# A change to a kernel

A Trainium2 kernel in raw Bass. Each change is traced through the code before it is run; then its result is given, and at the end why.

## The inputs

From the reference program:

~~~python
kernel_name = 'mk_xattn_ffn_d2_seqx_r4_2155e6'
~~~

The reference program's inputs, by name, type and shape:

~~~text
x: float32 [8, 256, 256]
ctx_1024: float32 [8, 256, 256]
mask_Bx1x1xS2_ff0: float32 [8, 1, 1, 256]
L0_xattn_cq_w: float32 [256, 256]
L0_xattn_cq_b: float32 [256]
L0_xattn_ck_w: float32 [256, 256]
L0_xattn_ck_b: float32 [256]
L0_xattn_cv_w: float32 [256, 256]
L0_xattn_cv_b: float32 [256]
L0_xattn_co_w: float32 [256, 256]
L0_xattn_co_b: float32 [256]
L0_xattn_co_g: float32 [256]
L0_xattn_co_be: float32 [256]
L0_xattn_sq_w: float32 [256, 256]
L0_xattn_sq_b: float32 [256]
L0_xattn_sk_w: float32 [256, 256]
L0_xattn_sk_b: float32 [256]
L0_xattn_sv_w: float32 [256, 256]
L0_xattn_sv_b: float32 [256]
L0_xattn_so_w: float32 [256, 256]
L0_xattn_so_b: float32 [256]
L0_xattn_so_g: float32 [256]
L0_xattn_so_be: float32 [256]
L0_xattn_fi_w: float32 [256, 1024]
L0_xattn_fi_b: float32 [1024]
L0_xattn_fo_w: float32 [1024, 256]
L0_xattn_fo_b: float32 [256]
L0_xattn_fo_g: float32 [256]
L0_xattn_fo_be: float32 [256]
L0_ffn_router_w: float32 [8, 256]
L0_ffn_router_b: float32 [8]
L0_ffn_experts_inter: float32 [7, 256, 1024]
L0_ffn_experts_out: float32 [7, 1024, 256]
L1_xattn_W_q: float32 [256, 256]
L1_xattn_b_q: float32 [256]
L1_xattn_W_k: float32 [256, 256]
L1_xattn_b_k: float32 [256]
L1_xattn_W_v: float32 [256, 256]
L1_xattn_b_v: float32 [256]
L1_xattn_W_o: float32 [256, 256]
L1_xattn_b_o: float32 [256]
L1_ffn_w_router: float32 [256]
L1_ffn_W1: float32 [256, 1024]
L1_ffn_b1: float32 [1024]
L1_ffn_W2: float32 [1024, 256]
L1_ffn_b2: float32 [256]
~~~

## The kernel

This version passes the check below. Parts that the changes do not touch are left out, as marked.

~~~python
from contextlib import ExitStack
import concourse.bass as bass
import numpy as np
from concourse import mybir
F32 = mybir.dt.float32
F32R = mybir.dt.float32r
U32 = mybir.dt.uint32
ACT = mybir.ActivationFunctionType
ALU = mybir.AluOpType
AX = mybir.AxisListType
P = 128
B, S, D, H = 8, 256, 256, 16
DH = D // H
NT = B * S // P
TB = S // P
# ... lines 16 to 19 left out
NE = 7
CAP = B * S // 8
# ... lines 22 to 27 left out
NA = 2 * B
NSET = 3
STEP, F_STEP, E_STEP, M_STEP = 8, 13, 7, 5
T_F0 = STEP * (NA + 1) + 3.5
T_E0 = T_F0 + F_STEP * (B - 1) + 54
T_C0 = T_E0 + E_STEP * NE + 24
T_M0 = T_C0 + STEP * (B - 1) + 18.5
(R_CV, R_CO, R_CG, R_CBE, R_SV, R_SO, R_SG, R_SBE, R_FO, R_FG, R_FBE) = range(11)
(R_LV, R_LO, R_B2, R_RT) = range(4)
SEMS = '''x_ld0 x_ld1 w_ld0 w_ld1 w_ld2 w_ld3 wraw_ld0 wraw_ld1 w_lo_s rowsF_ld rowsC_ld small_ld rowsA_ld mw_ld mask_in mask_out mask_zero zero_out
    ctx_ld ctx_hi_s x_ld2 x_ld3 mask_ld0 mask_ld1 mask_ld2 stk_k0 stk_k1 stk_k2 stk_q0 stk_q1 stk_q2 stk_m0 stk_m1 stk_m2
    ident_s zeros_s init_d init_p vext_s cols_s mask_s w0_hi w0_lo xbe_s consts_s
    xn_var xn_ready h_ready ctx_ready hT_ps hT_hi_s hT_ready q_ps q_hi_s q_split k_ps k_hi_s k_split v_ps v_ready
    s_ps s_max mT_ps m_row st_ps exp_done pv_ps o_ev oT_ps o_norm aT_ps aT_hi_s aT_ready op_ps res_s ln_var resb_ready
# ... lines 42 to 48 stand in the diff
        self.eng, self.sem, self.n = eng, sem, 0
    def __call__(self, ins):
        self.n += 1
        ins.then_inc(self.sem, 1)
        self.eng.wait_ge(self.sem, self.n)
def side_by_side(*programs):
    waiting = [(next(p), n, p) for n, p in enumerate(programs)]
    while waiting:
        step, n, p = min(waiting, key=lambda w: w[:2])
        waiting.remove((step, n, p))
        try:
            waiting.append((next(p), n, p))
        except StopIteration:
            pass
def build(nc, x, ctxT, mask, wA, colA, rowA, fi, fo, fib, rw, rb, ein, eout, wC, colC, rowC, w1, w2, b1, out):
    moe_in = nc.dram_tensor("moe_in", [NE * CAP, D], F32, kind="Internal").ap()
    moe_out = nc.dram_tensor("moe_out", [NE * CAP + 1, D], F32, kind="Internal").ap()
# ... lines 66 to 73 left out
    with scope[0] as root:
        ps = root.enter_context(nc.psum_tensor("ps", [P, 8 * 512], F32))
        S_PS, T_PS, PV_PS = ps[:, 0:1024], ps[:, 1024:2048], ps[:, 2048:2560]
        G = [ps[:, 2560 + 512 * i:3072 + 512 * i] for i in range(3)]
        xres = sb("xres", [P, NT, D])
# ... lines 79 to 95 left out
        mv = [sb(f"mv{i}", [P, TB, 2]) for i in range(2)]
        var = [sb(f"var{i}", [P, TB]) for i in range(2)]
        rstd = [sb(f"rstd{i}", [P, TB]) for i in range(2)]
# ... lines 99 to 114 left out
        wsel = sb("wsel", [P, NT, 2])
# ... lines 116 to 139 left out
        _, gat = overlay([("fill_g", [P, 14336])] + [("gat", [P, 4, TB, 2, D])])
# ... lines 141 to 149 left out
        sm = {k: sem(k) for k in SEMS}
# ... lines 151 to 173 left out
        def hb(n):
            return hres[:, TB * (n % B):TB * (n % B) + TB, :]
        def xb(n):
            return xres[:, TB * (n % B):TB * (n % B) + TB, :]
        def used(n):
            return n // NSET + 1
        ITEMS = range(3 * B)
# ... lines 181 to 187 left out
        def start_of(n):
            return STEP * n if n < NA else T_C0 + STEP * (n - NA)
# ... lines 190 to 200 left out
        def kv_start(n):
            return T_E0 + (n - NA + 5) * E_STEP if n in (NA, NA + 1) else start_of(n)
# ... lines 203 to 212 left out
        T_CHUNK = [6 + 9 * i for i in range(8)] + [STEP * B + 30 + 9 * i for i in range(4)] + [T_E0 + 5 + 3 * i for i in range(4)]
# ... lines 214 to 234 left out
        E_USE = [E_BUF[:e].count(E_BUF[e]) for e in range(NE)]
        def expert_start(e):
            return T_E0 + E_STEP * e
# ... lines 238 to 249 left out
        RT = dict(wts=0, rank=128, rmask=256, tmp=384, valid=512, slotx=640, gt=768, eq=1024, pick=1280, part=1344)
        with nc.Block() as block:
            @block.sync
            def _(sp):
                def setup():
                    yield -100
                    sp.dma_start(xres[:, 0:TB, :], x_t[:, 0:TB, :]).then_inc(sm["x_ld0"], 16)
# ... lines 257 to 261 left out
                    sp.dma_start(xres[:, TB:2 * TB, :], x_t[:, TB:2 * TB, :]).then_inc(sm["x_ld1"], 16)
# ... lines 263 to 265 left out
                    sp.dma_start(xres[:, 2 * TB:4 * TB, :], x_t[:, 2 * TB:4 * TB, :]).then_inc(sm["x_ld2"], 16)
                    yield -6.4
                    sp.dma_start(xres[:, 4 * TB:NT, :], x_t[:, 4 * TB:NT, :]).then_inc(sm["x_ld3"], 16)
# ... lines 269 to 275 left out
                    for i in range(NE * CAP // P):
                        yield 28 + 4 * i
                        sp.dma_start(moe_in[i * P:(i + 1) * P, :], zeros[:]).then_inc(sm["zero_out"], 16)
                    sp.dma_start(moe_out[NE * CAP:NE * CAP + 1, :], zeros[0:1, :]).then_inc(sm["zero_out"], 16)
# ... lines 280 to 285 left out
                    yield T_E0 + 2
# ... lines 287 to 297 left out
                def context(n):
                    yield kv_start(n) - 20 if n else -99
# ... lines 300 to 311 left out
                def stack_k(n):
                    j = n % NSET
                    yield kv_start(n) - 6.7 if n else -9
                    if n >= NA + NSET or NSET <= n < NA:
                        sp.wait_ge(sm["st_ps"], HG * (n - NSET + 1))
                    elif n >= NA:
                        sp.wait_ge(sm["kst_one"], n - NA + 1)
                    elif n:
# ... lines 320 to 332 left out
                def stack_q(n):
# ... lines 334 to 338 left out
                    elif n >= NA:
                        sp.wait_ge(sm["kst_one"], n - NA + 1)
                    elif n:
# ... lines 342 to 350 left out
                def expert_weights(e):
                    yield (T_F0 + 2, T_F0 + 10, ffn_start(7) + 13, ffn_start(7) + 27, *(expert_start(k) + 7.5 for k in (0, 1, 4)))[e]
                    if e == 0:
                        sp.wait_ge(sm["st_ps"], HG * NA)
                    elif e == 1:
                        sp.wait_ge(sm["op_ps"], NA)
                    elif e < 4:
# ... lines 358 to 363 left out
                def expert_tokens(e):
                    yield expert_start(e) - (4 if e < 2 else 8)
# ... lines 366 to 370 left out
                    sp.dma_start(XE[e % 2][:], moe_in[e * CAP:(e + 1) * CAP, :].rearrange("(t p) d -> p t d", p=P)).then_inc(sm[f"xe_ld{e % 2}"], 16)
                def expert_store(e):
                    yield expert_start(e) + 7.8
                    sp.wait_ge(sm["y_ready"], e + 1)
                    sp.dma_start(moe_out[e * CAP:(e + 1) * CAP, :].rearrange("(t p) d -> p t d", p=P), YE[e % 2].rearrange("p (t d) -> p t d", t=TB)).then_inc(sm[f"st_y{e % 2}"], 16)
                def store(i):
                    yield mod_start(i) + 7
                    sp.wait_ge(sm["x_out"], i + 1)
                    sp.dma_start(out_t[:, TB * i:TB * (i + 1), :], xb(i)).then_inc(sm["st_out"], 16)
                side_by_side(setup(), weights(), *(context(n) for n in ITEMS if layer(n) != SELF),
                             *(stack_k(n) for n in ITEMS), *(stack_q(n) for n in ITEMS),
                             *(expert_weights(e) for e in range(NE)), *(expert_tokens(e) for e in range(NE)), *(expert_store(e) for e in range(NE)),
                             *(store(i) for i in range(B)))
                sp.wait_ge(sm["st_out"], 16 * B)
                sp.wait_ge(sm["zero_out"], 16 * (NE * CAP // P + 1))
            @block.tensor
            def _(pe):
                def source(n):
# ... lines 389 to 400 stand in the diff
                    if layer(n) == SELF:
                        pe.wait_ge(sm["h_ready"], n - B + 1)
                    else:
                        pe.wait_ge(sm["xn_ready"], n + 1 if n < B else n - B + 1)
                    pe_transpose(pe, G[0], hb(n)).then_inc(sm["hT_ps"], 1)
                    yield t0 - 10.8
                    pe.wait_ge(sm["hT_ready"], n + 1)
                    if n == 0:
                        pe.wait_ge(sm["w0_lo"], 2)
                    elif n == B:
                        pe.wait_ge(sm["w_lo_s"], 4)
# ... lines 412 to 418 stand in the diff
                        pe.wait_ge(sm["q_split"], n + 1)
                    if layer(n) != SELF:
                        pe.wait_ge(sm["ctx_ready"], n + 1 if n < B else n - B + 1)
                    if n == 0:
                        pe.wait_ge(sm["w0_lo"], 1)
                    elif n == NA:
# ... lines 425 to 429 left out
                    elif n == NA:
                        pe.wait_ge(sm["xT_s"], 5)
                    elif n == NA + 1:
                        pe.wait_ge(sm["xT_s"], NE - 1)
                        pe.wait_ge(sm["v_ready"], n)
                    elif r <= 3:
                        pe.wait_ge(sm["v_ready"], n)
                    pe_project(pe, G[1], W[layer(n)][2], source(n)).then_inc(sm["v_ps"], 1)
                def attention(n):
                    j, t0, last_item = n % NSET, start_of(n), end_of(n)
                    for p in range(HG):
# ... lines 441 to 446 left out
                        if n == NA and p == 0:
                            pe.wait_ge(sm["erelu"], 2 * NE)
                        elif n != first_of(n) or p == HG:
                            pe.wait_ge(sm["s_max"], HG * n + p)
                        elif p >= 2:
# ... lines 452 to 461 left out
                    if n == NA:
                        pe.wait_ge(sm["y_ready"], NE)
                    elif n:
# ... lines 465 to 468 left out
                    for p in range(HG):
# ... lines 470 to 480 left out
                        if p in (2, 4, 7):
                            yield from pv(n, p // 3)
                    yield from pv(n, 3)
# ... lines 484 to 501 left out
                def pv(n, u):
# ... lines 503 to 508 left out
                    elif u == (3 if lead(n) else 2):
# ... lines 510 to 520 left out
                def ffn(f):
# ... lines 522 to 527 left out
                    pe_transpose(pe, G[0], hb(f)).then_inc(sm["fT_ps"], 1)
                    for i, pair in enumerate((S_PS, T_PS)):
# ... lines 530 to 534 left out
                        elif i == 0:
# ... lines 536 to 564 left out
                    pe_transpose(pe, G[1], hb(f)).then_inc(sm["lT_ps"], 1)
# ... lines 566 to 587 left out
                def expert(e):
                    t0, (win, wout), xT = expert_start(e), e_weights(e), XT[e % 2]
# ... lines 590 to 594 left out
                    elif e >= 5:
# ... lines 596 to 613 left out
                    for t in range(TB):
                        for k in range(KF):
                            yield t0 + 3.4 + 1.7 * t
                            if t == 0 and k % 4 == 0:
# ... lines 618 to 622 left out
                                elif k == 0:
# ... lines 624 to 627 left out
                def mod(i):
                    t0 = mod_start(i)
                    yield t0 - 6
                    pe.wait_ge(sm["spread_s"], i + 1)
                    if i:
                        pe.wait_ge(sm["onehot"], i)
# ... lines 634 to 637 left out
                    last.then_inc(sm["srow_ps"], 1)
                    yield t0 - 3
                    pe.wait_ge(sm["onehot"], i + 1)
                    if i:
                        pe.wait_ge(sm["selT_s"], i)
                    else:
                        pe.wait_ge(sm["s_max"], HG * 3 * B)
                    for k in range(KD):
                        for t in range(TB):
                            last = pe.matmul(S_PS[:, k * P:(k + 1) * P], hb(i)[:, t, k * P:(k + 1) * P], oh[:, t, :], start=(t == 0), stop=(t == TB - 1))
                    last.then_inc(sm["sel_ps"], 1)
                    if i:
                        pe.wait_ge(sm["ohT_s"], i)
                    for t in range(TB):
                        last = pe.transpose(S_PS[:, 512 + t * P:512 + (t + 1) * P], oh[:, t, :], ident[:])
                    last.then_inc(sm["ohT_ps"], 1)
                    yield t0
                    pe.wait_ge(sm["selT_s"], i + 1)
# ... lines 656 to 676 left out
                    pe.wait_ge(sm["ohT_s"], i + 1)
# ... lines 678 to 680 left out
                side_by_side(*(queries(n) for n in ITEMS), *(keys_values(n) for n in ITEMS), *(attention(n) for n in ITEMS),
                             *(ffn(f) for f in range(B)), *(route(g) for g in range(len(GROUPS))), *(expert(e) for e in range(NE)),
                             *(mod(i) for i in range(B)))
            @block.scalar
            def _(act):
                def setup():
                    yield -100
                    act.dma_start(mrow, mask).then_inc(sm["mask_in"], 16)
                    yield -96
                    act.wait_ge(sm["ctx_ld"], 16)
                    act.activation(c_hi[0][:], ctx_raw[:], ACT.Copy).then_inc(sm["ctx_hi_s"], 1)
                    for i, at in ((1, -95), (0, -94), (2, -11), (3, -3)):
                        yield at
                        act.wait_ge(sm[f"w_ld{i}"], 16)
                        act.activation(w0_hi[:, i], w0_raw[i], ACT.Copy, scale=QSCALE if i == 0 else 1.0).then_inc(sm["w0_hi"], 1)
                def mask_rows():
                    yield -93
                    act.wait_ge(sm["mask_s"], 1)
                    for c in range(2):
                        act.dma_start(mask_dram[0:B, c], mhl[:, c, :].bitcast(F32).unsqueeze(1).to_broadcast([B, HG, S])).then_inc(sm["mask_out"], 16)
                    yield -20
                    act.wait_ge(sm["zeros_s"], 1)
                    act.dma_start(mask_dram[B], zeros[0:2, :].unsqueeze(1).to_broadcast([2, HG, S])).then_inc(sm["mask_zero"], 16)
                def high(n, which, at):
                    part, col, bank = (q_parts, 2 * layer(n), G[0]) if which == "q" else (k_parts, 2 * layer(n) + 1, k_bank(n))
                    yield at
                    if n == 0 and which == "k":
                        act.wait_ge(sm["cols_s"], 35)
                    if n == NA and which == "k":
                        act.wait_ge(sm["rt_idx"], len(GROUPS))
                    act.wait_ge(sm[f"{which}_ps"], n + 1)
                    if n:
                        act.wait_ge(sm[f"stk_{which}{(n - 1) % NSET}"], 96 * used(n - 1))
                    for m in range(KD):
                        last = act.activation(part[:, 0, m, :], bank[:, m * S:(m + 1) * S], ACT.Identity, bias=cols[:, col, m:m + 1])
                    last.then_inc(sm[f"{which}_hi_s"], 1)
                def queries(n):
                    t0 = start_of(n)
                    yield t0 - 12.95
                    act.wait_ge(sm["hT_ps"], n + 1)
                    if n:
                        act.wait_ge(sm["v_ps"], n)
                    act.activation(flat(hT_hi[:]), G[0], ACT.Copy).then_inc(sm["hT_hi_s"], 1)
                    yield from high(n, "q", t0 - 10.1)
                def attention(n):
                    t0 = start_of(n)
                    yield t0 + (7.97 if lead(n) else 8.5)
                    t0 -= lead(n)
                    act.wait_ge(sm["mT_ps"], n + 1)
                    if n:
                        act.wait_ge(sm[f"stk_m{(n - 1) % NSET}"], 32 * used(n - 1))
                    act.activation(m_hi[:], PV_PS[0:H, 0:S], ACT.Copy).then_inc(sm["m_row"], 1)
                    for p in range(HG):
                        yield t0 + 10.6 + p
                        act.wait_ge(sm["st_ps"], HG * n + p + 1)
                        if n == NA and p < 4:
                            act.wait_ge(sm["efc2_ps"], NE)
                        if HG * n + p >= 4:
                            act.wait_ge(sm["pv_ps"], (HG * n + p - 4) // 2 + 1)
                        act.activation(probs[p % 4][:].rearrange("p i t s -> p (i t s)"), T_PS, ACT.Exp).then_inc(sm["exp_done"], 1)
                        if p in (2, 4, 7):
                            yield from evacuate(n, p // 3)
                    yield from evacuate(n, 3)
                    yield start_of(n) + 22.9
                    act.wait_ge(sm["aT_ps"], n + 1)
                    act.activation(flat(aT_hi[:]), G[1], ACT.Copy).then_inc(sm["aT_hi_s"], 1)
# ... lines 747 to 783 left out
                def expert(e):
                    t0, hidden = expert_start(e), e_hidden(e)
# ... lines 786 to 790 left out
                    for i, pair in enumerate((S_PS, T_PS)):
# ... lines 792 to 795 left out
                        elif e:
                            act.wait_ge(sm["hid_ready"], 2 * B)
                        act.activation(hidden[i], pair, ACT.Relu).then_inc(sm["erelu"], 1)
                def mod(i):
                    t0 = mod_start(i)
                    yield t0 - 5.5
                    act.wait_ge(sm["score_s"], i + 1)
                    act.activation(sig[:, i], score[:, i], ACT.Tanh, scale=0.5).then_inc(sm["sig_t"], 1)
                    yield t0 - 2
                    act.wait_ge(sm["sel_ps"], i + 1)
                    if i:
                        act.wait_ge(sm["mfc1_ps"], 2 * i)
                    act.activation(selT[:].rearrange("p k s -> p (k s)"), S_PS[:, 0:KD * P], ACT.Copy).then_inc(sm["selT_s"], 1)
                    yield t0 + 0.7
                    act.wait_ge(sm["ohT_ps"], i + 1)
                    if i:
                        act.wait_ge(sm["upd_ps"], i)
                    act.activation(ohT[:].rearrange("p t s -> p (t s)"), S_PS[:, 512:512 + TB * P], ACT.Copy).then_inc(sm["ohT_s"], 1)
                    for m in range(KF):
                        yield t0 + 1 + 0.4 * m
                        act.wait_ge(sm["mfc1_ps"], 2 * i + m // 4 + 1)
# ... lines 817 to 823 stand in the diff
            def _(gp):
                ch = Chain(gp, sm["pchain"])
                def setup():
                    yield -100
                    gp.memset(half[:], -0.5).then_inc(sm["ident_s"], 1)
# ... lines 829 to 840 left out
                    gp.wait_ge(sm["zero_out"], 16 * (NE * CAP // P + 1))
# ... lines 842 to 851 left out
                    gp.iota(ebase[:], pattern=[[CAP, 8]], base=-1 - NE * CAP, channel_multiplier=0,
                            allow_small_or_imprecise_dtypes=True).then_inc(sm["consts_s"], 1)
                    yield T_C0 + 20
# ... lines 855 to 859 left out
                def weights():
                    for i in range(NCHUNK):
# ... lines 862 to 869 left out
                        if scale != 1.0:
                            ch(gp.tensor_scalar(raw, raw, scale, None, ALU.mult))
                        ch(gp.tensor_copy(hi, raw))
                        gp.tensor_tensor(lo, raw, hi.bitcast(F32), ALU.subtract).then_inc(sm["w_lo_s"], 1)
                def context(n):
                    yield kv_start(n) - 15
# ... lines 876 to 879 left out
                    elif n != NA + 1 and n >= 2:
                        gp.wait_ge(sm["v_ps"], n - 1)
                    ch(gp.tensor_copy(c_hi[i][:], ctx_raw[:]))
                    gp.tensor_tensor(c_lo[i][:], ctx_raw[:], c_hi[i][:].bitcast(F32), ALU.subtract).then_inc(sm["ctx_ready"], 1)
                def power(i, done=None):
                    last = gp.tensor_tensor(rstd[i][:], var[i][:], half[:], ALU.pow)
                    if done is None:
                        ch(last)
                    else:
                        last.then_inc(done, 1)
                def normed(dst, src, i):
                    for t in range(TB):
                        last = gp.tensor_scalar(dst[:, t, :], src[:, t, :], mv[i][:, t, 0:1], rstd[i][:, t:t + 1], ALU.subtract, ALU.mult)
                    return last
                def affine(dst, src, g, be):
                    ch(gp.tensor_tensor(src, src, rows[:, g, :].unsqueeze(1).to_broadcast([P, TB, D]), ALU.mult))
                    return gp.tensor_tensor(dst, src, rows[:, be, :].unsqueeze(1).to_broadcast([P, TB, D]), ALU.add)
                def add_row(dst, row):
                    return gp.tensor_tensor(dst, dst, rows[:, row, :].unsqueeze(1).to_broadcast([P, TB, D]), ALU.add)
                def attention(n):
                    a, t0 = layer(n), start_of(n)
# ... lines 901 to 909 stand in the diff
                        if n == NA:
                            gp.wait_ge(sm["rowsC_ld"], 16)
                        add_row(xb(n), R_SV + R_LO).then_inc(sm["resb_ready"], 1)
                    else:
                        if n == 0:
                            gp.wait_ge(sm["rowsA_ld"], 16)
                        elif n == B:
                            gp.wait_ge(sm["small_ld"], 80)
                        gp.wait_ge(sm["hT_ps"], n + 1)
                        add_row(hb(n), R_SO if a else R_CO).then_inc(sm["resb_ready"], 1)
                    yield t0 + (29.8 if n < end_of(n) - 2 else 26.4)
                    if n == 0:
                        gp.wait_ge(sm["small_ld"], 80)
                    gp.wait_ge(sm["ln_var"], n + 1)
                    power(1)
                    if a == SECOND:
                        normed(hb(n), xb(n), 1).then_inc(sm["h_ready"], 1)
                        gp.wait_ge(sm["h_ready"], n + 1)
                        gp.tensor_tensor(xb(n), xb(n), hb(n), ALU.add).then_inc(sm["xh_s"], 1)
                    else:
                        ch(normed(res, res, 1))
                        affine(hb(n), res[:], R_SG if a else R_CG, R_SBE if a else R_CBE).then_inc(sm["h_ready"], 1)
                def ffn(f):
# ... lines 933 to 937 left out
                    add_row(hb(f), R_CO).then_inc(sm["resb_ready"], 1)
                    yield t0 + 2
                    add_row(xb(f), R_CBE).then_inc(sm["xbe_s"], 1)
                    yield t0 + 27.6
                    gp.wait_ge(sm["f_var"], f + 1)
                    power(1, sm["f_sc"])
                    yield t0 + 31.8
                    gp.wait_ge(sm["f_var2"], f + 1)
                    power(0, sm["f_sc2"])
                def scatter(g):
                    a, b = tiles_of(g)
                    for t in range(a, b):
                        yield route_at(g, 5) + 2.5 + 2.6 * (t - a)
                        if t == a:
                            gp.wait_ge(sm["rt_idx"], g + 1)
                            gp.wait_ge(sm["fh_ready"], GROUPS[g][1])
                            gp.wait_ge(sm["zero_out"], 16 * (NE * CAP // P + 1))
                        for r in range(2):
# ... lines 956 to 962 stand in the diff
                    if b >= 4:
                        gp.wait_ge(sm["comb_s"], b - 3)
# ... lines 965 to 971 stand in the diff
                    if i:
                        gp.wait_ge(sm["srow_ps"], i)
                    else:
                        gp.wait_ge(sm["comb_s"], B)
                    gp.tensor_copy(spread[:], score[:, i].unsqueeze(2).to_broadcast([P, TB, P])).then_inc(sm["spread_s"], 1)
                side_by_side(setup(), weights(), *(context(n) for n in ITEMS if n and layer(n) != SELF), *(attention(n) for n in ITEMS),
# ... lines 978 to 980 left out
            def _(dve):
                ch = Chain(dve, sm["dchain"])
                bn_count = [0]
                def setup():
                    yield -100
                    dve.memset(kst[0][:].bitcast(F32), 1.0).then_inc(sm["init_d"], 1)
                    yield -96
                    dve.wait_ge(sm["ctx_hi_s"], 1)
                    dve.tensor_tensor(c_lo[0][:], ctx_raw[:], c_hi[0][:].bitcast(F32), ALU.subtract).then_inc(sm["ctx_ready"], 1)
                    yield -93
                    dve.wait_ge(sm["cols_s"], 32)
                    for i in (0, 2, 4):
                        dve.tensor_scalar(cols[:, i, :], cols[:, i, :], QSCALE, None, ALU.mult).then_inc(sm["cols_s"], 1)
                def mask_rows():
                    yield -94.5
                    dve.wait_ge(sm["mask_in"], 16)
                    ch(dve.tensor_scalar(mrow, mrow, -3.0e38, None, ALU.max))
                    ch(dve.tensor_copy(mhl[:, 0, :], mrow))
                    dve.tensor_tensor(mhl[:, 1, :], mrow, mhl[:, 0, :].bitcast(F32), ALU.subtract).then_inc(sm["mask_s"], 1)
                def first_weights():
                    for count, (i, at) in enumerate(((1, -95), (0, -94), (2, -10.9), (3, -3))):
                        yield at
                        dve.wait_ge(sm["w0_hi"], count + 1)
                        dve.scalar_tensor_tensor(w0_lo[:, i], w0_raw[i], QSCALE if i == 0 else 1.0, w0_hi[:, i].bitcast(F32),
# ... lines 1005 to 1011 stand in the diff
                    dve.wait_ge(sm["st_y0"], 16 * 4)
                    dve.wait_ge(sm["st_y1"], 16 * 3)
                    ch(dve.memset(vext[0][:], 1.0))
                def stats(src, i):
# ... lines 1016 to 1018 left out
                    for t in range(TB):
                        last = dve.bn_aggr(mv[i][:, t, :], bn[i][:, t, :])
                    ch(last)
                    return dve.tensor_scalar(var[i][:], mv[i][:, :, 1], EPS, None, ALU.add)
                def later(n, at):
                    return 25.6 if n >= end_of(n) - 2 else at
                def slow_stats(src, i, at, done):
# ... lines 1026 to 1028 left out
                    yield at
                    bn_count[0] += 1
                    dve.wait_ge(sm["bn_s"], bn_count[0])
                    for t in range(TB):
                        last = dve.bn_aggr(mv[i][:, t, :], bn[i][:, t, :])
                    ch(last)
                    dve.tensor_scalar(var[i][:], mv[i][:, :, 1], EPS, None, ALU.add).then_inc(done, 1)
                def low(dst_hi, dst_lo, bank):
                    return dve.tensor_tensor(flat(dst_lo[:]), bank, flat(dst_hi[:]).bitcast(F32), ALU.subtract)
                def split(n, which, at):
                    part, col, bank = (q_parts, 2 * layer(n), G[0]) if which == "q" else (k_parts, 2 * layer(n) + 1, k_bank(n))
                    yield at
                    if n == 0 and which == "k":
                        dve.wait_ge(sm["cols_s"], 35)
                    dve.wait_ge(sm[f"{which}_hi_s"], n + 1)
                    for m in range(KD):
                        last = dve.scalar_tensor_tensor(part[:, 1, m, :], bank[:, m * S:(m + 1) * S], cols[:, col, m:m + 1],
                                                        part[:, 0, m, :].bitcast(F32), ALU.add, ALU.subtract)
                    last.then_inc(sm[f"{which}_split"], 1)
# ... lines 1048 to 1054 stand in the diff
                            dve.wait_ge(sm["x_ld2"], 16)
                        elif n == 4:
                            dve.wait_ge(sm["x_ld3"], 16)
                        if n:
                            dve.wait_ge(sm["xn_ready"], n if n < B else n - B)
# ... lines 1060 to 1069 stand in the diff
                    dve.wait_ge(sm["v_ps"], n + 1)
                    if n == 0:
                        dve.wait_ge(sm["rowsA_ld"], 16)
                    if n == B:
                        dve.wait_ge(sm["small_ld"], 80)
                    if n == NA:
                        dve.wait_ge(sm["rowsC_ld"], 16)
                    if n >= NSET:
                        dve.wait_ge(sm["pv_ps"], 4 * (n - NSET + 1))
                    else:
                        dve.wait_ge(sm["vext_s"], n + 1)
                    for t in range(TB):
                        last = dve.tensor_tensor(vext[j][:, t, :, 0:DH], G[1][:, t * D:(t + 1) * D].rearrange("p (h d) -> p h d", d=DH),
                                                 rows[:, R_SV if layer(n) else R_CV, :].rearrange("p (h d) -> p h d", d=DH), ALU.add)
                    last.then_inc(sm["v_ready"], 1)
                def attention(n):
# ... lines 1086 to 1096 left out
                    for t in range(TB):
                        grp = grps[t]
                        dve.wait_ge(sm["rsum_s"], 2 * n + t + 1)
                        last = dve.tensor_tensor(attn[:, t, :].rearrange("p (s g d) -> p g s d", s=2, g=HG), grp[:, :, :, 0:DH],
                                                 rsum[:, t, :].rearrange("p (g s) -> p g s", s=2).unsqueeze(3).to_broadcast([P, HG, 2, DH]), ALU.mult)
# ... lines 1102 to 1110 left out
                    if layer(n) == SECOND:
                        dve.tensor_tensor(flat(xb(n)), G[2], flat(xb(n)), ALU.add).then_inc(sm["res_s"], 1)
                        yield t0 + later(n, 28.6)
                        dve.wait_ge(sm["res_s"], n + 1)
                        yield from slow_stats(xb(n), 1, t0 + later(n, 29.6), sm["ln_var"])
                        yield t0 + 36
                        dve.wait_ge(sm["h_ready"], n + 1)
                        for t in range(TB):
                            last = dve.tensor_tensor_reduce(res[:, t, :], hb(n)[:, t, :], rows[:, R_SV + R_RT, :], 1.0, 0.0, ALU.mult, ALU.add,
                                                            score[:, n - NA, t:t + 1])
                        last.then_inc(sm["score_s"], 1)
                    else:
                        dve.tensor_tensor(flat(res[:]), G[2], flat(hb(n)), ALU.add).then_inc(sm["res_s"], 1)
                        yield t0 + later(n, 28.6)
                        dve.wait_ge(sm["res_s"], n + 1)
                        yield from slow_stats(res, 1, t0 + later(n, 29.6), sm["ln_var"])
                def ffn(f):
# ... lines 1128 to 1132 left out
                    for i in range(2):
                        yield t0 + 5.2 + 3.2 * i
                        dve.wait_ge(sm["hid_hi"], 2 * f + i + 1)
                        dve.tensor_tensor(g_lo[:, 4 * i:4 * i + 4, :].rearrange("p k s -> p (k s)"), g[i],
                                          g_hi[:, 4 * i:4 * i + 4, :].rearrange("p k s -> p (k s)").bitcast(F32), ALU.subtract).then_inc(sm["hid_ready"], 1)
# ... lines 1138 to 1144 left out
                    dve.tensor_tensor(flat(res[:]), PV_PS, flat(hb(f)), ALU.add).then_inc(sm["fres_s"], 1)
                    dve.wait_ge(sm["fres_s"], f + 1)
                    stats(res, 1).then_inc(sm["f_var"], 1)
                    for t in range(TB):
                        last = dve.scalar_tensor_tensor(res[:, t, :], res[:, t, :], mv[1][:, t, 0:1], rows[:, R_CG, :], ALU.subtract, ALU.mult)
# ... lines 1150 to 1153 left out
                    for t in range(TB):
                        last = dve.scalar_tensor_tensor(xb(f)[:, t, :], res[:, t, :], rstd[1][:, t:t + 1], xb(f)[:, t, :], ALU.mult, ALU.add)
                    last.then_inc(sm["x_add"], 1)
                    dve.wait_ge(sm["x_add"], f + 1)
                    stats(xb(f), 0).then_inc(sm["f_var2"], 1)
                    yield t0 + 32.4
                    dve.wait_ge(sm["f_sc2"], f + 1)
                    for t in range(TB):
                        last = dve.tensor_scalar(hb(f)[:, t, :], xb(f)[:, t, :], mv[0][:, t, 0:1], rstd[0][:, t:t + 1], ALU.subtract, ALU.mult)
# ... lines 1163 to 1165 left out
                    dve.tensor_tensor(lg[:, TB * f:TB * (f + 1), :], G[1][:, 0:16].rearrange("p (t e) -> p t e", e=8),
                                      rbr[:].unsqueeze(1).to_broadcast([P, TB, 8]), ALU.add).then_inc(sm["lg_done"], 1)
                def route(g):
# ... lines 1169 to 1173 left out
                    def square(name):
                        at = RT[name] + 640 * (g % 2)
                        return rt[:, at:at + 64 * nt].rearrange("p (t e f) -> p t e f", e=8, f=8)
                    def by_rank(name):
                        at = RT[name] + 640 * (g % 2)
                        return rt[:, at:at + 16 * nt].rearrange("p (t r e) -> p t r e", r=2, e=8)
# ... lines 1180 to 1189 left out
                    dve.tensor_tensor(tmp, lg[:, a:b, :], red[:, a:b].unsqueeze(2).to_broadcast(sh), ALU.subtract).then_inc(sm["rt_e"], 1)
                    yield route_at(g, 1)
                    dve.wait_ge(sm["rt_exp"], g + 1)
                    ch(dve.tensor_reduce(red[:, a:b], wts, AX.X, ALU.add))
                    ch(dve.reciprocal(red[:, a:b], red[:, a:b]))
                    ch(dve.tensor_tensor(wts, wts, red[:, a:b].unsqueeze(2).to_broadcast(sh), ALU.mult))
# ... lines 1196 to 1199 left out
                    ch(dve.tensor_tensor(eq, eq, lower[:].unsqueeze(1).to_broadcast(sh2), ALU.mult))
                    yield route_at(g, 3)
                    ch(dve.tensor_tensor(gt, gt, eq, ALU.add))
                    ch(dve.tensor_reduce(rank, gt, AX.X, ALU.add))
                    ch(dve.tensor_scalar(tmp, rank, 2.0, None, ALU.is_lt))
                    dve.scalar_tensor_tensor(rmask, wts, 0.0, tmp, ALU.is_gt, ALU.mult).then_inc(sm["rt_m"], 1)
                    dve.wait_ge(sm["rt_m"], g + 1)
                    dve.tensor_tensor(pick, rank.unsqueeze(2).to_broadcast(sh3), rno[:].unsqueeze(1).to_broadcast(sh3), ALU.is_equal)
                    ch(dve.tensor_tensor(noop[:, a:b], wts[:, :, 7], rmask[:, :, 7], ALU.mult))
                    ch(dve.tensor_reduce(count[:], rmask.rearrange("p t e -> p e t"), AX.X, ALU.add))
# ... lines 1210 to 1212 left out
                    dve.scalar_tensor_tensor(valid[:, :, 0:NE], cum[:, :, 0:NE], float(CAP), rmask[:, :, 0:NE], ALU.is_le, ALU.mult)
                    ch(dve.tensor_tensor(slotx, cum, ebase[:].unsqueeze(1).to_broadcast(sh), ALU.add))
                    ch(dve.tensor_tensor(pick, pick, valid.unsqueeze(2).to_broadcast(sh3), ALU.mult))
                    ch(dve.tensor_tensor(part, pick, slotx.unsqueeze(2).to_broadcast(sh3), ALU.mult))
                    ch(dve.tensor_reduce(slf[:, a:b, :], part, AX.X, ALU.add))
                    dve.tensor_scalar(slu[:, a:b, :], slf[:, a:b, :], float(NE * CAP), None, ALU.add).then_inc(sm["rt_idx"], 1)
                    ch(dve.tensor_tensor(msum[:], msum[:], count[:], ALU.add))
                    yield route_at(g, 6)
                    ch(dve.tensor_tensor(part, pick, wts.unsqueeze(2).to_broadcast(sh3), ALU.mult))
                    ch(dve.tensor_reduce(wsel[:, a:b, :], part, AX.X, ALU.add))
                def expert(e):
                    yield expert_start(e) + 7.2
# ... lines 1225 to 1228 left out
                def keep(b):
                    yield T_E0 + 2 + 5 * b
                    if b == 0:
                        dve.wait_ge(sm["fh_ready"], B)
                    for t in range(TB * b, TB * b + TB):
# ... lines 1234 to 1246 stand in the diff
                def mod(i):
                    t0 = mod_start(i)
                    yield t0 - 5
                    dve.wait_ge(sm["srow_ps"], i + 1)
# ... lines 1251 to 1253 left out
                    for t in range(TB):
                        dve.tensor_scalar(cmp[:, 0, :], srow, score[:, i, t:t + 1], None, ALU.is_gt, ALU.add, accum_out=above[:, t, 0:1])
                        ch(dve.scalar_tensor_tensor(cmp[:, 1, :], srow, score[:, i, t:t + 1], infront[:, t, :], ALU.is_equal, ALU.mult, accum_out=above[:, t, 1:2]))
                    ch(dve.tensor_tensor(trank[:], above[:, :, 0], above[:, :, 1], ALU.add))
                    if i:
                        dve.wait_ge(sm["ohT_ps"], i)
                    for t in range(TB):
                        last = dve.tensor_scalar(oh[:, t, :], slot_no, trank[:, t:t + 1], None, ALU.is_equal)
                    last.then_inc(sm["onehot"], 1)
                    dve.wait_ge(sm["sig_t"], i + 1)
                    ch(dve.tensor_scalar(sig[:, i], sig[:, i], 0.5, 0.5, ALU.mult, ALU.add))
                    yield t0 + 4.5
                    dve.wait_ge(sm["mfc2_ps"], i + 1)
                    dve.tensor_tensor(proc[:], PV_PS[:, 0:D], rows[:, R_SV + R_B2, :], ALU.add).then_inc(sm["proc_s"], 1)
                    yield t0 + 6
                    dve.wait_ge(sm["upd_ps"], i + 1)
                    dve.wait_ge(sm["xh_s"], i + 1)
                    for t in range(TB):
# ... lines 1272 to 1278 stand in the diff
    import numpy as _np
    import concourse.bacc as _bacc
    from concourse import mybir as _mybir
    from concourse.bass_utils import run_bass_kernel_spmd as _run
# ... lines 1283 to 1290 left out
    data = {
# ... lines 1292 to 1300 left out
        "ein": g["L0_ffn_experts_inter"].reshape(NE * D, F), "eout": g["L0_ffn_experts_out"].reshape(NE * F, D),
# ... lines 1302 to 1316 left out
~~~

## The check

Each version is built for the chip and then run in the instruction-level simulator with its race detector on. The run must end, and the outputs must be finite and agree with the reference within bounds. A version can fail by a data race, a semaphore race, a deadlock, NaN or inf, wrong values, a read of memory that it has not written, or a refusal by the build. The simulator fills memory that was never written with NaN and refuses most reads of bytes that still belong to an earlier tile.

## Change 1, to the kernel above

~~~diff
--- before.py
+++ after.py
@@ -42,7 +42,7 @@
     fT_ps fT_hi_s fT_ready fc1_ps gelu hid_hi hid_ready fc2_ps fres_s f_var f_sc x_add f_var2 f_sc2 fh_ready
     lT_ps lT_ready log_ps lg_done rt_e rt_exp rt_m cum_ps rt_idx scat
     ew_ld0 ew_ld1 ew_ld2 ew_ld3 xe_ld0 xe_ld1 xT_ps xT_s efc1_ps erelu efc2_ps y_ready st_y0 st_y1 kst_one
-    gat_ld0 gat_ld1 gat_ld2 gat_ld3 comb_a comb_s xh_s score_s spread_s srow_ps onehot sel_ps selT_s ohT_ps ohT_s sig_t
+    x_pow gat_first gat_ld0 gat_ld1 gat_ld2 gat_ld3 comb_a comb_s xh_s score_s spread_s srow_ps onehot sel_ps selT_s ohT_ps ohT_s sig_t
     mfc1_ps mgelu mfc2_ps proc_s upd_ps x_out st_out dchain pchain bn_s rsum_s'''.split()
 class Chain:
     def __init__(self, eng, sem):
@@ -389,12 +389,12 @@
                     return (hT_hi, hT_lo) if layer(n) == SELF else (c_hi[n % 2], c_lo[n % 2])
                 def queries(n):
                     t0 = start_of(n)
-                    yield t0 - 13.4
+                    yield t0 - (13.4 if n != NA + 2 else 12.9)
                     if n == 0:
                         pe.wait_ge(sm["ident_s"], 2)
                     if n == NA:
                         pe.wait_ge(sm["k_split"], n + 2)
-                    elif n in (1, NA + 1):
+                    elif n in (1, NA + 1, NA + 2):
                         pe.wait_ge(sm["q_split"], n)
                     elif n:
                         pe.wait_ge(sm["k_split"], n)
@@ -412,7 +412,7 @@
                     pe_project_T(pe, G[0], W[layer(n)][0], (hT_hi, hT_lo)).then_inc(sm["q_ps"], 1)
                 def keys_values(n):
                     t0, r = kv_start(n), n - first_of(n)
-                    yield t0 - 8.8 if n else -15
+                    yield t0 - (8.8 if n != NA + 2 else 7.95) if n else -15
                     if n == NA + 1:
                         pe.wait_ge(sm["k_split"], n)
                     elif n and n != NA:
@@ -817,7 +817,7 @@
                         if i >= 2 and m == 0:
                             act.wait_ge(sm["mfc2_ps"], i - 1)
                         act.activation(mg[:, i % 2, m, :], T_PS[:, m * P:(m + 1) * P], ACT.Gelu_apprx_tanh, bias=b1c[:, m:m + 1]).then_inc(sm["mgelu"], 1)
-                side_by_side(setup(), mask_rows(), *(queries(n) for n in ITEMS), *(high(n, "k", kv_start(n) - 8.1 if n else -14.5) for n in ITEMS), *(attention(n) for n in ITEMS),
+                side_by_side(setup(), mask_rows(), *(queries(n) for n in ITEMS), *(high(n, "k", kv_start(n) - (8.1 if n != NA + 2 else 7.1) if n else -14.5) for n in ITEMS), *(attention(n) for n in ITEMS),
                              *(ffn(f) for f in range(B)), *(route(g) for g in range(len(GROUPS))), *(expert(e) for e in range(NE)),
                              *(mod(i) for i in range(B)))
             @block.gpsimd
@@ -901,9 +901,11 @@
                     if a != SELF:
                         yield t0 - 17
                         gp.wait_ge(sm["xn_var"], n + 1 if n < B else n - B + 1)
-                        power(0)
-                        last = normed(hb(n), xb(n), 0)
-                        last.then_inc(sm["xn_ready"], 1)
+                        if n in (NA, NA + 1):
+                            power(0, sm["x_pow"])
+                        else:
+                            power(0)
+                            normed(hb(n), xb(n), 0).then_inc(sm["xn_ready"], 1)
                     yield t0 - 3
                     if a == SECOND:
                         gp.wait_ge(sm["xn_ready"], n - B + 1)
@@ -956,7 +958,7 @@
                             gp.indirect_dma_start(moe_in, bass.IndirectOffsetOnAxis(ap=slu[:, t, r:r + 1], axis=0), hres[:, t, :], None,
                                                   bounds_check=NE * CAP - 1, oob_is_err=False).then_inc(sm["scat"], 16)
                 def gather(b):
-                    yield T_E0 + E_STEP * NE + 2 + 0.5 * b if b < 2 else start_of(NA + b - 2) - 16.9
+                    yield T_E0 + E_STEP * NE + 2 + 0.5 * b if b < 2 else T_C0 - (16.9, 8.5)[b - 2] if b < 4 else start_of(NA + b - 2) - 16.9
                     if b == 0:
                         gp.wait_ge(sm["st_y0"], 16 * 4)
                         gp.wait_ge(sm["st_y1"], 16 * 3)
@@ -965,7 +967,7 @@
                     for t in range(TB):
                         for r in range(2):
                             gp.indirect_dma_start(gat[:, b % 4, t, r, :], None, moe_out, bass.IndirectOffsetOnAxis(ap=slu[:, TB * b + t, r:r + 1], axis=0),
-                                                  bounds_check=NE * CAP, oob_is_err=False).then_inc(sm[f"gat_ld{b % 4}"], 16)
+                                                  bounds_check=NE * CAP, oob_is_err=False).then_inc(sm["gat_first" if b + t == 0 else f"gat_ld{b % 4}"], 16)
                 def mod(i):
                     yield mod_start(i) - 7
                     gp.wait_ge(sm["score_s"], i + 1)
@@ -1005,7 +1007,7 @@
                                                  ALU.mult, ALU.subtract).then_inc(sm["w0_lo"], 1)
                 def second_stacks():
                     for e, j in ((2, 1), (3, 2), (6, 0)):
-                        yield expert_start(e) + 8
+                        yield expert_start(e) + 8 if e < 6 else T_C0 - 3
                         dve.wait_ge(sm["efc2_ps"], e + 1)
                         dve.memset(kst[j][:].bitcast(F32), 1.0).then_inc(sm["kst_one"], 1)
                     yield T_C0 + 9
@@ -1048,7 +1050,7 @@
                 def queries(n):
                     t0 = start_of(n)
                     if layer(n) != SELF:
-                        yield (-97, -25)[n] if n < 2 else t0 - 21.4
+                        yield (-97, -25)[n] if n < 2 else t0 - (19.35 if n == NA + 1 else 21.4)
                         if n < 2:
                             dve.wait_ge(sm[f"x_ld{n}"], 16)
                         elif n == 2:
@@ -1060,10 +1062,16 @@
                         if layer(n) == SECOND:
                             dve.wait_ge(sm["comb_s"], n - NA + 1)
                         stats(xb(n), 0).then_inc(sm["xn_var"], 1)
+                    if n in (NA, NA + 1):
+                        yield t0 - (21 if n == NA else 17.2)
+                        dve.wait_ge(sm["x_pow"], n - NA + 1)
+                        for t in range(TB):
+                            last = dve.tensor_scalar(hb(n)[:, t, :], xb(n)[:, t, :], mv[0][:, t, 0:1], rstd[0][:, t:t + 1], ALU.subtract, ALU.mult)
+                        last.then_inc(sm["xn_ready"], 1)
                     yield t0 - 12.45
                     dve.wait_ge(sm["hT_hi_s"], n + 1)
                     low(hT_hi, hT_lo, G[0]).then_inc(sm["hT_ready"], 1)
-                    yield from split(n, "q", t0 - 9.4)
+                    yield from split(n, "q", t0 - (5.6 if n == NA + 1 else 8.3 if n == NA + 2 else 9.4))
                 def values(n):
                     yield kv_start(n) - 4.35
                     j = n % NSET
@@ -1234,13 +1242,19 @@
                         last = dve.scalar_tensor_tensor(xres[:, t, :], hres[:, t, :], noop[:, t:t + 1], xres[:, t, :], ALU.mult, ALU.add)
                     ch(last)
                 def combine(b):
-                    yield start_of(NA + b) - 23.4
-                    dve.wait_ge(sm[f"gat_ld{b % 4}"], 64 * (b // 4 + 1))
+                    at = T_C0 - (23.4, 12.3, 7.4, 4)[b] if b < 4 else start_of(NA + b) - 23.4
+                    yield at
+                    if b == 0:
+                        dve.wait_ge(sm["gat_first"], 32)
+                        dve.scalar_tensor_tensor(xres[:, 0, :], gat[:, 0, 0, 0, :], wsel[:, 0, 0:1], xres[:, 0, :], ALU.mult, ALU.add)
+                    dve.wait_ge(sm[f"gat_ld{b % 4}"], 64 * (b // 4 + 1) - (0 if b % 4 else 32))
                     for r in range(2):
                         if r:
-                            yield start_of(NA + b) - 22.4
+                            yield at + (1 if b != 1 else 0.3)
                             dve.wait_ge(sm["comb_a"], b + 1)
                         for t in range(TB):
+                            if b == 0 and r == 0 and t == 0:
+                                continue
                             tile = TB * b + t
                             last = dve.scalar_tensor_tensor(xres[:, tile, :], gat[:, b % 4, t, r, :], wsel[:, tile, r:r + 1], xres[:, tile, :], ALU.mult, ALU.add)
                         last.then_inc(sm["comb_a" if r == 0 else "comb_s"], 1)
@@ -1272,7 +1286,7 @@
                         last = dve.scalar_tensor_tensor(xb(i)[:, t, :], PV_PS[:, t * D:(t + 1) * D], sig[:, i, t:t + 1], xb(i)[:, t, :], ALU.mult, ALU.add)
                     last.then_inc(sm["x_out"], 1)
                 side_by_side(setup(), mask_rows(), first_weights(), second_stacks(), *(queries(n) for n in ITEMS),
-                             *(split(n, "k", kv_start(n) - 7.4 if n else -14.3) for n in ITEMS), *(values(n) for n in ITEMS),
+                             *(split(n, "k", kv_start(n) - (7.4 if n != NA + 2 else 6.4) if n else -14.3) for n in ITEMS), *(values(n) for n in ITEMS),
                              *(attention(n) for n in ITEMS), *(ffn(f) for f in range(B)), *(route(g) for g in range(len(GROUPS))),
                              *(expert(e) for e in range(NE)), *(keep(b) for b in range(B)), *(combine(b) for b in range(B)), *(mod(i) for i in range(B)))
 def kernel(**inputs):
~~~

### Trace

**1. The hunks in order.**
- SEMS gains `x_pow` and `gat_first`.
- PE `queries`: item 18 (NA + 2) yields at t0-12.9 and waits `q_split` 18, no longer `k_split` 18. Bank G[0].
- PE `keys_values`: item 18 yields at t0-7.95.
- ACT `high` k(18) yields at t0-7.1.
- Pool `attention`: for items 16 and 17, `power(0, sm["x_pow"])` only; the normalisation leaves Pool.
- Pool `gather`: times for b=2,3; the two DMAs of b=0, t=0 count on `gat_first`.
- DVE `second_stacks`: the memset of kst[0] moves to T_C0-3.
- DVE `queries`: new stats time for 17, new normalisation of hb(16), hb(17) incrementing `xn_ready`, new q split times for 17 and 18.
- DVE `combine`: new times, an early update of tile 0, changed `gat_ld` thresholds.
- DVE split k(18) at t0-6.4.

**2. Times.** T_F0=139.5, T_E0=284.5, T_C0=357.5. Starts: 16 at 357.5, 17 at 365.5, 18 at 373.5, 19 at 381.5. kv_start: 319.5, 326.5, 373.5. These times order each engine's program only.

**3. Gather counts.** Does each wait equal the full DMA total? For b=0, t=0 the two gathers give `gat_first` 32, and t=1 gives `gat_ld0` 32. The waits are 32 and `64*1 - 32` = 32. For b=4, four gathers take `gat_ld0` to 32+64=96, and the wait is 128-32=96. For b=1 it is 64, for b=7 it is 128, both unchanged sums. Every wait is for all outstanding increments, as the Trainium skill's DMA page asks. Gather 4 waits `comb_s` 1, so its increments cannot mix with the wait for 32.

**4. Combine b=0.** The early op writes xres tile 0 from gat[0,0,0]. In r=0, t=0 is skipped, so `last` is the t=1 op and increments `comb_a` to 1. Then r=1 waits `comb_a` 1 and reads tile 0. Is the early write complete? DVE is strict FIFO (the Trainium skill's TensorE page), the early op precedes the t=1 op, and the DRAIN keeps the next op back until the pipe is empty. The wait on t=1's completion therefore covers it. gat[0,0,1] is covered by `gat_first` 32. Each (tile, r) is added exactly once, so the arithmetic is unchanged.

**5. DVE order of combine against stats.** combine(0): 334.1, 335.1; stats(16) 336.1 wants `comb_s` 1. combine(1): 345.2, 345.5; stats(17) 346.15 wants 2. combine(2): 350.1, 351.1; stats(18) 352.1 wants 3. combine(3): 353.5, 354.5; stats(19) 360.1 wants 4. combine(4) is at 366.1. All producers stand first in the same program.

**6. Normalisation on DVE, item 16.** stats(16) waits `xn_ready` 8, writes mv[0] (chained) and var[0], and sets `xn_var` 9. Pool waits 9, computes rstd[0], and sets `x_pow` 1. DVE waits 1, then writes hb(16) with `subtract, mult` and pointer scalars mv and rstd, the form `ffn` already issues on DVE. `xn_ready` becomes 9. Pool's `add_row(xb(n), ...)` waits `xn_ready` 9, so it cannot overwrite xb(16) while DVE reads it. PE's transpose waits 9 too.

**7. Item 17 and item 18.** stats(17) waits `xn_ready` 9, so mv[0] and var[0] are rewritten after both Pool's pow and DVE's read. Pool's second pow waits `xn_var` 10, which follows that, so rstd[0] is free. stats(18) waits `xn_ready` 10, and Pool's item 18 pow waits `xn_var` 11. The dropped chain wait after `power(0)` left no Pool reader behind it for these items.

**8. Two engines increment `xn_ready`.** Can a wait be met by the wrong one? Increments 1..8 are Pool's, 9 and 10 are DVE's, 11 onward Pool's. DVE waited 8 before starting 9. Pool's 11 follows `xn_var` 11, which DVE gives after waiting 10. The order is total.

**9. Old readers of hb(16), hb(17).** `keep(b)` reads hres on DVE at 286.5..321.5 and is chained. The scatters' completion is tied to the expert loads in lines left out; the gathers wait `st_y0` 64 and `st_y1` 48, and DVE has waited for those gathers. That is the same history Pool acquired through `xn_var`.

**10. Blocked-engine cycle?** DVE stands at 336.5 waiting for Pool's 340.5 entry. Pool before it has gathers 0 and 1 (335.5, 336), needing the stores of experts up to 6, whose DVE `y_ready` entry is 333.7, already past. Contexts are at 304.5, 311.5 and 358.5. The second wait is DVE 348.3 on Pool 348.5; Pool in between has gather(2) at 340.6, with no DVE need. gather(3) at 349 is after the pow and its combine is at 353.5. No cycle.

**11. G[0] with the late q split of 17.** DVE split q(17) moves from 356.1 to 359.9, while PE's transpose(18) overwrites G[0] at 360.6. Is there an ordering? `elif n in (1, NA + 1, NA + 2): pe.wait_ge(sm["q_split"], n)` asks 18, which is item 17's split. The removed `k_split` 18 was already required by queries(16), whose wait is n+2=18, so nothing is lost. Item 17's ACT read of G[0] precedes its split through `q_hi_s` 18.

**12. ACT and PE around 18.** ACT stands at 360.55 waiting `hT_ps` 19 from PE 360.6; PE needs split q(17), whose ACT half is at 355.4, before it. PE keys(18) at 365.55 waits `q_split` 19 from DVE 365.2, whose ACT half is 363.4. That needs stack q(17), after 359.9. k: PE 365.55, ACT 366.4, DVE 367.1; PE queries(19) at 368.1 waits `k_split` 19. Monotone.

**13. SP.** stack_k(18) is at 366.8, now ahead of DVE's 367.1, so SP may stand briefly. The printed DVE entries up to 367.1 (combine 366.1, vext memset 366.5) need only Pool gathers and old stores. The issuer of the `stk_m` stack is left out.

**14. kst memset.** The third `kst_one` comes at 354.5; kst[0] is item 18's slot (18%3=0), and stack_k(18) waits 3. Items 16 and 17 need 1 and 2, from experts 2 and 3 as before.

**15. q_parts.** ACT high q(18) waits `stk_q2` for item 17, which follows split q(17), so part[:,0] is not overwritten early.

**16. Weighing.** No fault is found. The riskiest new access is PE's transpose of item 18 into G[0] against the later DVE split of 17, closed by the new `q_split` wait. The remaining risk is a cycle through left-out SP lines. The forecast is a pass.

Verdict before the run: it passes the check (chance of passing: 87 in 100).

### Result

The version passed the check. It also gave the right result on a Trainium2 chip.

## Why change 1 passed

A near version failed with a data race:

~~~text
PsumBankConflict: PSUM bank conflict (core 0): PE WRITE(ps) and the earlier Activation READ(ps) both use PSUM bank 5, partitions 0-31, and nothing orders them: the earlier instruction is Activation instruction #445 and engine PE is only synchronized with Activation instructions through #443.
Prior Instruction I-8395 : ACT Activation out=[dt.float32r@q_parts_set+256:[[1024, 128], [1, 256]]] in=[dt.float32@ps_set+2816:[[4096, 128], [1, 256]], dt.float32@cols_set+9:[[12, 128], [1, 1]], 1, 0] func=ActivationFunctionType.Identity  update:S[q_hi_s]++1
[cut]
~~~

From that version to this one (the hunks that bear on the fault; 9 others are left out):

~~~diff
--- before.py
+++ after.py
@@ -395,5 +395,5 @@
                     if n == NA:
                         pe.wait_ge(sm["k_split"], n + 2)
-                    elif n in (1, NA + 1):
+                    elif n in (1, NA + 1, NA + 2):
                         pe.wait_ge(sm["q_split"], n)
                     elif n:
~~~

The place most likely to break is PSUM bank 5, `G[0]`. It holds the q projection of item 17 until ACT (365.5-10.1 = 355.4) and DVE (now 365.5-5.6 = 359.9) have read it. PE's transpose of item 18 overwrites it at 373.5-12.9 = 360.6. These are program positions and order nothing across engines.

The line that keeps it right is `elif n in (1, NA + 1, NA + 2):` with `pe.wait_ge(sm["q_split"], n)`. For item 18 it demands `q_split` 18, item 17's split. That split waits for `q_hi_s` 18, so ACT's reads are finished as well.

The near version lacked `NA + 2` there and fell to `pe.wait_ge(sm["k_split"], n)`. `k_split` 18 belongs to item 17's keys, placed at 326.5-7.4 = 319.1, long before its q reads. Its message names a PE write in bank 5 against an ACT read at ps+2816, the second half of `G[0]`, updating `q_hi_s`. The bias offset 9 gives column 4, a `SECOND` query. Item 17 is likely, since the message prints no item.

The older kernel also used `k_split` for item 18, but split q(17) at 356.1. Another DVE-to-PE wait, likely `s_max`, then probably carried the order; its deciding lines are left out. The rule comes from the message, and the Trainium skill's PSUM page agrees: engines must be kept apart by bank and quadrant.

The trace in hindsight. The forecast was right. Step 11 decided it: it asked what orders transpose(18) after the late split of 17, and closed it with `q_split` 18 and, through `q_hi_s` 18, ACT's read. 

Step 4 leans on the DRAIN, which the skill's VectorE page warns does not make a same-engine read after write safe. The wait on `comb_a` after the following op is the better closing.

Steps 9, 12 and 13 rest partly on left-out lines: the scatter-to-expert waits, the time of stack_q(17) and the `stk_m` stack. The simulator run settles their race and deadlock doubts for this version, and the right result on the chip is reported separately.

To carry over. When a reader of a shared PSUM bank is moved later in its engine's program, check that the next writer waits on that reader's count, or on the count of a compute instruction or an explicit drain that comes after it in that engine's program, or on a count that itself waited for it; a count for another product of the same item, as `k_split` for `q_split`, does not cover it when that count is placed before the reader, as here.
